# A change to a kernel

A Trainium2 kernel in raw Bass. Each change is traced through the code before it is run; then its result is given, and at the end why.

## The inputs

From the reference program:

~~~python
kernel_name = 'mk_perceiver_d1_seqx_r4_73dd31'
~~~

The reference program's inputs, by name, type and shape:

~~~text
x: float32 [1, 128, 512]
ctx_2048: float32 [1, 12544, 512]
mask_BxS2_ff1: float32 [1, 12544]
L0_xattn_Wq: float32 [512, 512]
L0_xattn_bq: float32 [512]
L0_xattn_Wk: float32 [512, 512]
L0_xattn_bk: float32 [512]
L0_xattn_Wv: float32 [512, 512]
L0_xattn_bv: float32 [512]
L0_xattn_Wqf: float32 [64, 32]
L0_xattn_Wkf: float32 [64, 32]
L0_xattn_Wo: float32 [512, 512]
L0_xattn_bo: float32 [512]
L0_attn_w_qkv: float32 [1536, 512]
L0_attn_w_swiglu: float32 [4096, 512]
L0_attn_w_out: float32 [512, 2048]
L0_ffn_w_router: float32 [2, 512]
L0_ffn_w_fc: float32 [2, 2048, 512]
L0_ffn_w_proj: float32 [2, 512, 2048]
~~~

## The kernel

This version passes the check below. Parts that the changes do not touch are left out, as marked.

~~~python
import concourse.bass as bass
from concourse import mybir
from contextlib import ExitStack
P = 128
D = 512
KC = D // P
NH = 16
HD = D // NH
FD = 64
NF = NH * FD
S_CTX = 12544
HALF = 256
# ... lines 13 to 17 left out
NT = S_CTX // P
GRP = P // HD
GF = GRP * FD
NPAIR = NF // P
# ... lines 22 to 28 left out
GK, GQ, GV = 0, 1, 2
GG, GU, GD = (3, 5, 7, 10), (4, 6, 8, 11), (9, 12, 13, 14)
GF_, GP = (15, 16, 17, 19, 21, 23, 25, 27), (18, 20, 22, 24, 26, 28, 29, 30)
NG = 31
NG_EARLY = 7
RAWS, HIS = 11, 8
EARLY = NG_EARLY * KC * D
# ... lines 36 to 45 stand in the diff
    ALU, ACT, AX = mybir.AluOpType, mybir.ActivationFunctionType, mybir.AxisListType
    ctx = ExitStack()
    with ctx:
        def sb(name, shape, dt=f32, where=ctx):
            return where.enter_context(nc.sbuf_tensor(name, shape, dt))
        def sem(name):
            return ctx.enter_context(nc.semaphore(name))
        scope = ExitStack()
        early = sb("early", [P, EARLY], f32, scope)
        scope.close()
        w_lo = [sb(f"w_lo{i}", [P, KC, D], f32r) for i in range(NG_EARLY)]
        x_sb = sb("x_sb", [P, D])
# ... lines 58 to 69 stand in the diff
        rms_eps = sb("rms_eps", [P, 1])
        ones = sb("ones", [P, PAIR])
        den = sb("den", [P, NH])
        rden = sb("rden", [P, NH])
        logit = sb("logit", [P, 8])
        w_router = sb("w_router", [P, KC, 2])
        phase = ExitStack()
# ... lines 77 to 84 left out
        keys_2 = sb("keys_2", [P, 2, NPAIR, CHUNK], f32r, phase)
        fb = sb("fb", [P, 2, 2, P], f32, phase)
        kf = sb("kf", [P, 2, NPAIR, P], f32, phase)
        kf_2 = sb("kf_2", [P, 2, NPAIR, 2, P], f32r, phase)
        v_2 = sb("v_2", [P, 2, NPAIR, 2, PAIR], f32r, phase)
        phase.close()
        kv_parts = sb("kv_parts", [P, NPAIR, 2, P])
        kv_k = sb("kv_k", [P, NPAIR, PAIR])
        ksum_k = sb("ksum_k", [P, NPAIR, PAIR])
# ... lines 94 to 102 left out
        x1 = sb("x1", [P, D])
        eq = sb("eq", [P, D])
        w_hi = [sb("w_hi0", [P, KC, D], f32r)]
        gate = sb("gate", [P, 2, D])
        hid = sb("hid", [P, 2, D])
        w_hi.append(sb("w_hi1", [P, KC, D], f32r))
        w_o = sb("w_o", [P, KC, D])
        w_hi.append(sb("w_hi2", [P, KC, D], f32r))
        raw_x = []
        def raw_slot(i):
            scope = ExitStack()
            raw_x.append(sb(f"raw{i}", [P, KC, D], f32, scope))
            scope.close()
# ... lines 116 to 118 left out
        w_hi += [sb("w_hi3", [P, KC, D], f32r), sb("w_hi4", [P, KC, D], f32r)]
        raw_slot(9)
        w_hi += [sb(f"w_hi{i}", [P, KC, D], f32r) for i in (5, 6, 7)]
        raw_slot(10)
        z1 = hid[:, 0, :]
        act_T = hid[:, 1, :].rearrange("p (k t) -> p k t", k=KC)
        def raw(g):
            r = g % RAWS
            if r < NG_EARLY:
                return early[:, r * KC * D:(r + 1) * KC * D].rearrange("p (k n) -> p k n", k=KC)
# ... lines 129 to 134 stand in the diff
        def staged(at, n):
            return early[:, STAGE + at:STAGE + at + n]
        wq = staged(0, KC * D).rearrange("p (k n) -> p k n", k=KC)
        wk_raw = staged(KC * D, KC * D).rearrange("p (m k n) -> p m k n", m=KC, k=KC)
        ctx_raw_b = early[:, 0:KC * HALF].rearrange("p (k t) -> p k t", k=KC)
        wv_raw = staged(2 * KC * D, KC * D).rearrange("p (k n) -> p k n", k=KC)
# ... lines 141 to 148 left out
        v_bank = bank("v_bank")
        f_ps = [bank("f_ps0"), bank("f_ps1")]
        kv_ps = ctx.enter_context(nc.psum_tensor("kv_ps", [P, NPAIR, 2, P], f32))
        kv_bank = [kv_ps[:, 2 * b:2 * b + 2, :, :].rearrange("p a b c -> p (a b c)") for b in range(4)]
        k_first = [k_bank, v_bank, kv_bank[2], kv_bank[3]]
        k_ps, v_ps = [k_bank[:, :], v_bank[:, :]], [kv_bank[1], kv_bank[2]]
# ... lines 155 to 161 stand in the diff
        ctxa_loaded = [sem("ctxa_loaded0"), sem("ctxa_loaded1")]
        bdk_loaded = sem("bdk_loaded")
        bias_loaded = sem("bias_loaded")
        wq_loaded = sem("wq_loaded")
        wv_loaded = sem("wv_loaded")
        mask_loaded = sem("mask_loaded")
# ... lines 168 to 208 left out
        kf_lo_ready = sem("kf_lo_ready")
# ... lines 210 to 224 left out
        o_done = sem("o_done")
        squares_ready = sem("squares_ready")
        gateq_ready = sem("gateq_ready")
        expk_ready = sem("expk_ready")
        wval_ready = sem("wval_ready")
        cum_done = sem("cum_done")
# ... lines 231 to 237 stand in the diff
        w_hi_ready = sem("w_hi_ready")
        w_lo_pool = sem("w_lo_pool")
        w_lo_dve = sem("w_lo_dve")
        group_used = sem("group_used")
        half_done = sem("half_done")
        wr_hi_ready = sem("wr_hi_ready")
# ... lines 244 to 249 left out
        wk_parts = [slice(0, 1), slice(1, 2), slice(2, 4)]
        ctx0_parts = [(ctx_raw, slice(0, 2), 0), (ctx_raw, slice(2, 4), 0), (ctx_raw_b, slice(0, 2), HALF),
                      (ctx_raw_b, slice(2, 4), HALF)]
        def wait_loaded(eng, g):
            r = g % RAWS
            if g < NG_EARLY:
                eng.wait_ge(early_loaded, 16 * NPIECE)
# ... lines 257 to 265 stand in the diff
        def _(sp):
            def load_wk(i):
                sp.dma_start(wk_raw[:, wk_parts[i], :, :], wk_in[:, wk_parts[i], :, :]).then_inc(wk_loaded[i], 16)
            load_wk(0)
            for b in range(2):
                ks = ctx0_parts[b][1]
                sp.dma_start(ctx_raw[:, ks, :], ctx_in[0, :, ks, :]).then_inc(ctxa_loaded[b], 16)
# ... lines 273 to 300 left out
            def load_group(g):
                sp.dma_start(raw(g).rearrange("p (h k) n -> p h (k n)", h=2),
                             stream_in[2 * g:2 * g + 2, :, :].rearrange("h p f -> p h f")).then_inc(slot_loaded[g % RAWS], 16)
            sp.wait_ge(v_done, NT)
            sp.dma_start(w_o[:, :, :], wo_in).then_inc(wo_loaded, 16)
            sp.wait_ge(f_done, JOBS * NT)
            load_group(7)
            load_group(8)
            sp.wait_ge(kv_done, NT + 1)
# ... lines 310 to 312 left out
            for g in range(RAWS, NG):
                sp.wait_ge(group_used, g - RAWS + 1)
                load_group(g)
            for b in range(2):
                cols = slice(b * D // 2, (b + 1) * D // 2)
                sp.wait_ge(out_ready, b + 1)
                sp.dma_start(out[0, :, cols], hid[:, 0, cols]).then_inc(out_stored, 16)
            sp.wait_ge(out_stored, 32)
        @block.gpsimd
        def _(pool):
            pool.memset(half[:, :], -0.5).then_inc(consts_set, 1)
            pool.memset(ones[:, :], 1.0).then_inc(consts_set, 1)
            pool.memset(ksum_acc[:, :], 0.0).then_inc(consts_set, 1)
# ... lines 326 to 329 left out
            def split_ctx_low(g, s, t, raw=ctx_raw):
                pool.wait_ge(ctx_hi_ready, g - TILES + 1)
                cols = slice(t * P, (t + 1) * P)
                pool.tensor_tensor(ctx_lo[:, s, :, cols], raw[:, :, t % 2 * P:(t % 2 + 1) * P],
                                   ctx_hi[:, s, :, cols].bitcast(f32), ALU.subtract).then_inc(ctx_lo_ready, 1)
            def add_features(n, t, first=False):
                pool.wait_ge(kf_ready, n + 1)
                pool.wait_ge(consts_set, 3) if first else pool.wait_ge(ksum_added, n)
                pool.tensor_tensor(ksum_acc[:, :].rearrange("p (j f) -> p j f", f=P),
                                   ksum_acc[:, :].rearrange("p (j f) -> p j f", f=P), kf[:, t % 2, :, :], ALU.add)\
# ... lines 340 to 349 left out
            pool.tensor_tensor(wv_lo[:, KC // 2:KC, :], wv_raw[:, KC // 2:KC, :],
                               wv_hi[:, KC // 2:KC, :].bitcast(f32), ALU.subtract).then_inc(wv_lo_ready, 1)
            for t in range(TILES):
                split_ctx_low(TILES + t, 1, t, (ctx_raw, ctx_raw_b)[t // 2])
            for t in range(TILES):
                split_ctx_low(2 * TILES + t, 0, t)
                add_features(t, t, first=t == 0)
# ... lines 357 to 359 left out
            period(LAST - 3, 1)
            period(LAST - 2, 0, splits=LAST_TILES)
            period(LAST - 1, 1, splits=0)
            pool.wait_ge(k_done, KC * (LAST + 1))
            pool.memset(kv_k[:, :, :], 0.0).then_inc(kv_zero, 1)
            pool.memset(ksum_k[:, :, :], 0.0).then_inc(kv_zero, 1)
# ... lines 366 to 391 stand in the diff
            act.activation(stat[:, 31:32], half[:, :], ACT.Copy)
            act.dma_start(bias_cols[:, 0:KC], bq_in).then_inc(bias_loaded, 16)
            act.dma_start(bias_cols[:, KC:2 * KC], bk_in).then_inc(bias_loaded, 16)
            act.dma_start(bdk, bdk_in).then_inc(bdk_loaded, 16)
            act.dma_start(bdq, bdq_in).then_inc(wq_loaded, 16)
            act.dma_start(mask[:, :], mask_in).then_inc(mask_loaded, 16)
# ... lines 398 to 400 left out
            def split_tile_high(s, t, raw=ctx_raw):
                act.activation(ctx_hi[:, s, :, t * P:(t + 1) * P], raw[:, :, t % 2 * P:(t % 2 + 1) * P], ACT.Copy)\
                   .then_inc(ctx_hi_ready, 1)
            def keys_high(c, s, m, src, n):
                act.wait_ge(k_done, KC * c + m + 1)
                for h in range(2):
                    rows = slice(PAIR * h, PAIR * (h + 1))
                    act.activation(keys_2[rows, s, 2 * m + h, 0:n], src[rows, 0:n], ACT.Identity,
                                   bias=bias_cols[rows, KC + m:KC + m + 1]).then_inc(k_hi_ready, 1)
            def values_high(n, t, first, bank=v_bank):
                act.wait_ge(v_done, n + 1)
                if not first:
                    act.wait_ge(kv_done, n - 1)
                act.activation(v_2[:, t % 2, :, 0, :], bank[:, :].rearrange("p (j e) -> p j e", e=PAIR),
                               ACT.Copy).then_inc(v_hi_ready, 1)
            def features_share(n, i, first):
                job = JOBS * n + i
                act.wait_ge(f_done, job + 1)
                if not (first and i < 2):
                    act.wait_ge(fsum_ready, job - 1)
                act.activation(fb[:, i % 2, :, :], f_ps[i % 2][:, :].rearrange("p (j x f) -> p j x f", j=2, x=2)
                               [:, :, 1, :], ACT.Copy).then_inc(fb_ready, 1)
            def features_high(n, t):
                act.wait_ge(kf_ready, n + 1)
                act.activation(kf_2[:, t % 2, :, 0, :], kf[:, t % 2, :, :], ACT.Copy).then_inc(kf_hi_ready, 1)
            def features_high_last(b):
                act.wait_ge(kf_ready, NT + b)
                js = slice(b * NPAIR // 2, (b + 1) * NPAIR // 2)
                act.activation(kf_2[:, 1, js, 0, :], kf[:, 1, js, :], ACT.Copy).then_inc(kf_hi_ready, 1)
            def tile(n, t, first=False, keys=(), splits=()):
                features_share(n, 0, first and t == 0)
                if not (first and t == 0):
                    features_high(n - 1, t - 1)
                features_share(n, 1, first and t == 0)
                values_high(n, t, first)
# ... lines 436 to 453 left out
            def split_wk_high(i):
                act.wait_ge(wk_loaded[i], 16)
                act.activation(wk_hi[:, wk_parts[i], :, :], wk_raw[:, wk_parts[i], :, :], ACT.Copy).then_inc(wk_hi_ready, 1)
            def split_ctx0_high(i):
                raw, ks, at = ctx0_parts[i]
                act.activation(ctx_hi[:, 0, ks, at:at + HALF], raw[:, ks, :], ACT.Copy).then_inc(ctx0_hi_ready, 1)
# ... lines 460 to 469 left out
            act.activation(bd[:, 0, :], bdk, ACT.Copy).then_inc(bd_hi_ready, 1)
            act.wait_ge(bias_loaded, 32)
            for m in range(KC):
                keys_high(0, 0, m, k_first[m], CHUNK)
                if m == 0:
                    act.wait_ge(wv_loaded, 16)
                    act.activation(wv_hi[:, :, :], wv_raw, ACT.Copy).then_inc(wv_hi_ready, 1)
# ... lines 477 to 483 left out
            for t in range(TILES):
                tile(t, t, first=t < 2, keys=((1, 1, t, k_bank, CHUNK),), splits=((4 + t // 2, 0, t),))
            with act.Fori(1, LAST - 3, 2) as c:
                period(c, 1)
                period(c + 1, 0)
            period(LAST - 3, 1)
            period(LAST - 2, 0, splits=LAST_TILES)
# ... lines 491 to 503 stand in the diff
            weight_half(0, 0)
            tile_last(NT - 1, 1)
            weight_half(0, 1)
            for b in range(2):
                features_high_last(b)
# ... lines 509 to 511 left out
            for h in range(2):
                rows, cols = slice(FD * h, FD * (h + 1)), slice(HD * h, HD * (h + 1))
                last = act.activation(ksum_k[rows, :, cols],
                                      v_bank[rows, :].rearrange("p (j e) -> p j e", e=PAIR)[:, :, cols], ACT.Copy)
            last.then_inc(ksum_ready, 1)
            act.wait_ge(kv_done, NT)
            for b in range(2):
                act.activation(kv_parts[:, 2 * b:2 * b + 2, :, :], kv_ps[:, 2 * b:2 * b + 2, :, :], ACT.Copy)\
                   .then_inc(kv_left[0], 1)
            act.wait_ge(den_done, 1)
            act.activation(den[:, :], den_ps[:, :].rearrange("p (h e) -> p h e", h=NH)[:, :, 0], ACT.Copy)\
               .then_inc(den_left, 1)
            weight_half(1, 1)
            act.wait_ge(v_done, NT)
            act.wait_ge(f_done, JOBS * NT)
            for g in (2, 3, 4):
                weight_high(g)
            act.wait_ge(kv_done, NT + 1)
            for g in (5, 6):
                weight_high(g)
            def turned_high(n):
                for b in range(2):
# ... lines 534 to 547 stand in the diff
            act.wait_ge(rms_ready, 1)
            act.activation(wexp, k_ps[1], ACT.Exp, scale=stat[:, 10:11]).then_inc(expk_ready, 1)
            act.wait_ge(group_used, GQ + 1)
# ... lines 551 to 562 stand in the diff
                act.wait_ge(group_used, GG[n] + 1)
# ... lines 564 to 589 stand in the diff
                if n >= 2:
                    act.wait_ge(hid_ready, nd + n - 1)
                act.activation(gate[:, n % 2, :], k_ps[n % 2], ACT.Copy, scale=0.5)\
                   .then_inc(fc_half_ready, 1)
            act.wait_ge(logit_neg_ready, 1)
# ... lines 595 to 605 stand in the diff
                pe.matmul(out_ps, st_lo, mv_hi, start=start, stop=False, **kw)
                pe.matmul(out_ps, st_hi, mv_lo, start=False, stop=False, **kw)
                return pe.matmul(out_ps, st_hi, mv_hi, start=False, stop=stop, **kw)
            def keys_0(m, b, first=False):
                cols = slice(b * HALF, (b + 1) * HALF)
                for k in range(KC):
                    if first and k % 2 == 0:
                        pe.wait_ge(ctx0_lo_ready, 2 * b + k // 2 + 1)
                    last = three(k_first[m][:, cols], wk_hi[:, m, k, :], wk_lo[:, m, k, :], ctx_hi[:, 0, k, cols],
                                 ctx_lo[:, 0, k, cols], k == 0, k == KC - 1)
# ... lines 616 to 638 left out
            def values_last(n, s, t, jobs):
# ... lines 640 to 642 left out
                for k in range(KC):
                    value_step(n, s, t, k, k_bank if t else v_bank)
                    feature_job(*jobs[k])
                    if t == 1 and k in (1, 2):
                        if k == 1:
                            pe.wait_ge(v_lo_ready, NT - 1)
                            pe.wait_ge(ksum_added, NT - LAST_TILES)
                        feature_sums(0, k - 1)
            def values_0(jobs):
# ... lines 652 to 658 left out
                for j in range(NPAIR):
                    last = pe.matmul(kv_bank[j // 4][:, (j % 4) * P:(j % 4 + 1) * P], bdq[:, (j % 2) * P:(j % 2 + 1) * P],
# ... lines 661 to 665 left out
            def feature_job(c, s, n, t, i, first=False):
                if t == 0:
                    pe.wait_ge(k_lo_ready, 2 * (KC * c + i + 1))
                if not (first and t == 0 and i < 2):
                    pe.wait_ge(fsum_ready, JOBS * n + i - 1)
                for j in (2 * i, 2 * i + 1):
                    last = pe.matmul(f_ps[i % 2][:, (j % 2) * 2 * P:(j % 2 + 1) * 2 * P],
# ... lines 673 to 675 left out
            def key_values(n, t, first=False):
                pe.wait_ge(v_lo_ready, n + 1)
                pe.wait_ge(kf_lo_ready, n + 1)
                for j in range(NPAIR):
                    last = key_value(j, t, first and j % 2 == 0, False)
# ... lines 681 to 686 left out
            def feature_sums(part, b):
                for j in range(b * NPAIR // 2, (b + 1) * NPAIR // 2):
                    last = pe.matmul(v_bank[:, j * PAIR:(j + 1) * PAIR],
                                     kf[:, part - 1, j, :] if part else ksum_acc[:, j * P:(j + 1) * P], ones[:, :],
                                     start=part == 0 and j == 0, stop=part == LAST_TILES, skip_group_check=True)
                return last
            def period_0():
                for t in range(TILES):
# ... lines 695 to 703 left out
                    if t > 0:
                        key_values(t - 1, t + 1, first=t == 1)
# ... lines 706 to 712 left out
            def period_last(c, s):
# ... lines 714 to 719 left out
                for b in range(2):
                    pe.wait_ge(kf_ready, NT + b)
                    last = feature_sums(2, b)
                last.then_inc(ksumT_done, 1)
                pe.wait_ge(v_lo_ready, NT)
                for b in range(2):
                    pe.wait_ge(kf_lo_ready, NT + b)
                    for j in range(b * NPAIR // 2, (b + 1) * NPAIR // 2):
# ... lines 728 to 733 left out
            def transposes(ps, src):
                for k in range(KC):
                    last = pe.transpose(ps[:, k * P:(k + 1) * P], src[:, k * P:(k + 1) * P], ident[:, :])
# ... lines 737 to 741 left out
                    last = pe.matmul(o_ps[b], act_T[:, k, :], w_o[:, k, b * D // 2:(b + 1) * D // 2], start=k == 0,
                                     stop=k == KC - 1)
                last.then_inc(o_done, 1)
            def wait_low(g, h):
                if (g, h) in DVE_PIECES:
                    pe.wait_ge(w_lo_dve, DVE_PIECES.index((g, h)) + 1)
# ... lines 748 to 758 stand in the diff
                        wait_low(g, k // 2)
                    pe.matmul(ps, x[:, k, :], low(g)[:, k, cols], start=False, stop=False)
            def lo_hi(g, ps, x, cols, stop, turned=0):
# ... lines 762 to 768 stand in the diff
                hi_hi(g, ps, act_hi, full, True, turned)
                hi_lo(g, ps, act_hi, full)
                lo_hi(g, ps, act_lo, full, True, turned).then_inc(group_used, 1)
            pe.wait_ge(consts_set, 3)
            keep_warm(3, ksum_acc[:, 0:P], ksum_acc[:, 0:D])
            for m in range(KC):
# ... lines 775 to 777 left out
            for m in range(KC):
                keys_0(m, 1, m == 0)
                if m == 0:
                    pe.wait_ge(ident_loaded, 16)
                    pe.wait_ge(z0_ready, 2)
                    transposes(f_ps[0], z0).then_inc(z0T_done, 1)
            pe.wait_ge(z0T_ready, 1)
            pe.wait_ge(wq_loaded, 32)
            for m in range(KC):
                for k in range(KC):
                    last = pe.matmul(f_ps[1][:, m * P:(m + 1) * P], wq[:, k, m * P:(m + 1) * P],
# ... lines 789 to 800 left out
            for j in range(NPAIR):
                last = pe.matmul(den_ps[:, j * PAIR:(j + 1) * PAIR], qf_T[:, j, :], ksum_k[:, j, :], start=True, stop=True)
            last.then_inc(den_done, 1)
            for part in range(2):
                for b in range(2):
                    pe.wait_ge(kv_left[b], part + 1)
                    for j in (4 * b + 2 * part, 4 * b + 2 * part + 1):
                        for x in range(2):
                            last = pe.matmul(f_ps[b][:, (j % 4) * P:(j % 4 + 1) * P], kv_parts[:, j, x, :], ident[:, :],
# ... lines 810 to 812 left out
            for j in range(NPAIR):
                if j % 4 == 0:
                    pe.wait_ge(kv_k_ready[j // 4], 1)
                last = pe.matmul(num_ps[:, j * PAIR:(j + 1) * PAIR], qf_T[:, j, :], kv_k[:, j, :],
                                 start=True, stop=True)
            last.then_inc(num_done, 1)
            def turn(n, src, ps):
                for b in range(2):
                    pe.wait_ge(act_ready, 2 * n - 1 + b)
                    for k in (0, 1):
                        last = pe.transpose(ps[b][:, k * P:(k + 1) * P], src[:, (2 * b + k) * P:(2 * b + k + 1) * P],
# ... lines 824 to 832 left out
            group(GK, k_ps[1], 2)
            group(GQ, k_ps[0])
            pe.wait_ge(tail_small_loaded, 16 * 4)
            pe.wait_ge(expk_ready, 1)
            pe.matmul(f_ps[0][:, :], tri[:, :], wexp, start=True, stop=True).then_inc(cum_done, 1)
            group(GV, v_ps[0])
            pe.wait_ge(wval_ready, 1)
            pe.matmul(f_ps[1][:, :], tri[:, :], wval, start=True, stop=True).then_inc(cum_done, 1)
            turn(3, att, turn_ps)
            def hidden_turn(n):
                pe.wait_ge(hid_ready, n + 1)
# ... lines 844 to 859 stand in the diff
            for n in range(nd + 2):
                if n < nd:
                    if n >= 2:
                        pe.wait_ge(hid_ready, n - 1)
                    group(GG[n], k_ps[n % 2], 0 if n else 3)
                    group(GU[n], v_ps[n % 2])
# ... lines 866 to 872 stand in the diff
                if n == 0:
                    hi_hi(GF_[0], k_ps[0], act_hi, full, True, 4)
                    hi_lo(GF_[0], k_ps[0], act_hi, full)
                    pe.wait_ge(actT_ready, 8)
                    pe.wait_ge(wr_ready, 1)
                    for k in range(KC):
# ... lines 879 to 881 left out
                    last.then_inc(logit_done, 1)
                    lo_hi(GF_[0], k_ps[0], act_lo, full, True).then_inc(group_used, 1)
                elif n < 2 * nd:
                    if n >= 2:
                        pe.wait_ge(hid_ready, nd + n - 1)
                    group(GF_[n], k_ps[n % 2])
# ... lines 888 to 894 stand in the diff
            def link(ins):
                links[0] += 1
                ins.then_inc(chain, 1)
                dve.wait_ge(chain, links[0])
            halves = [slice(0, D // 2), slice(D // 2, D)]
            def moments_of(src):
                link(dve.bn_stats(stat[:, 0:6], src))
                link(dve.bn_aggr(stat[:, 6:8], stat[:, 0:6]))
                dve.tensor_scalar(stat[:, 8:9], stat[:, 7:8], LN_EPS, None, ALU.add).then_inc(var_ready, 1)
            def normed(n, dst, src, ready):
                dve.wait_ge(rstd_ready, n)
                for cols in halves:
                    dve.tensor_scalar(dst[:, cols], src[:, cols], stat[:, 6:7], stat[:, 8:9],
                                      ALU.subtract, ALU.mult).then_inc(ready, 1)
            def keys_low(c, s, m, src, n):
                for h in range(2):
                    dve.wait_ge(k_hi_ready, 2 * (KC * c + m) + h + 1)
                    rows, other = slice(PAIR * h, PAIR * (h + 1)), slice(PAIR * (1 - h), PAIR * (2 - h))
                    dve.scalar_tensor_tensor(
                        out=keys_2[other, s, 2 * m + h, 0:n], in0=src[rows, 0:n],
                        scalar=bias_cols[rows, KC + m:KC + m + 1],
                        in1=keys_2[rows, s, 2 * m + h, 0:n].bitcast(f32), op0=ALU.add, op1=ALU.subtract)\
                       .then_inc(k_lo_ready, 1)
            def values_low(n, t, bank=v_bank):
                dve.wait_ge(v_hi_ready, n + 1)
                dve.tensor_tensor(v_2[:, t % 2, :, 1, :], bank[:, :].rearrange("p (j e) -> p j e", e=PAIR),
                                  v_2[:, t % 2, :, 0, :].bitcast(f32), ALU.subtract).then_inc(v_lo_ready, 1)
            def features_sum(n, t, i, first):
                if i == 0 and not first:
                    dve.wait_ge(ksum_added, n - 1)
                    dve.wait_ge(kf_lo_ready, n - 1)
                dve.wait_ge(fb_ready, JOBS * n + i + 1)
                dve.tensor_tensor(kf[:, t % 2, 2 * i:2 * i + 2, :],
                                  f_ps[i % 2][:, :].rearrange("p (j x f) -> p j x f", j=2, x=2)[:, :, 0, :],
                                  fb[:, i % 2, :, :], ALU.add).then_inc(fsum_ready, 1)
# ... lines 930 to 934 left out
            def features_low(n, t):
                dve.wait_ge(kf_hi_ready, n + 1)
                dve.tensor_tensor(kf_2[:, t % 2, :, 1, :], kf[:, t % 2, :, :], kf_2[:, t % 2, :, 0, :].bitcast(f32),
                                  ALU.subtract)\
                   .then_inc(kf_lo_ready, 1)
            def features_low_last(b):
                js = slice(b * NPAIR // 2, (b + 1) * NPAIR // 2)
                dve.wait_ge(kf_hi_ready, NT + b)
                dve.tensor_tensor(kf_2[:, 1, js, 1, :], kf[:, 1, js, :], kf_2[:, 1, js, 0, :].bitcast(f32),
                                  ALU.subtract).then_inc(kf_lo_ready, 1)
            def masked_features_last(b):
                js = slice(b * NPAIR // 2, (b + 1) * NPAIR // 2)
                dve.tensor_scalar(kf[:, 1, js, :], kf[:, 1, js, :], 0.0, mask[:, NT - 1:NT], ALU.max, ALU.mult)\
                   .then_inc(kf_ready, 1)
            def tile(n, t, first=False, keys=()):
                features_sum(n, t, 0, first)
                if not (first and t == 0):
                    features_low(n - 1, t - 1)
                features_sum(n, t, 1, False)
                if first and t == 0:
# ... lines 955 to 974 left out
            def queries_out():
                for b in range(2):
                    dve.wait_ge(qf_done, b + 1)
                    dve.tensor_scalar(qf_T[:, 4 * b:4 * b + 4, :], kv_bank[b].rearrange("p (k t) -> p k t", k=4),
                                      0.0, None, ALU.max).then_inc(qf_ready, 1)
            def wk_low(i):
                dve.wait_ge(wk_hi_ready, i + 1)
                dve.tensor_tensor(wk_lo[:, wk_parts[i], :, :], wk_raw[:, wk_parts[i], :, :],
                                  wk_hi[:, wk_parts[i], :, :].bitcast(f32), ALU.subtract).then_inc(wk_lo_ready, 1)
            def ctx0_low(i):
                raw, ks, at = ctx0_parts[i]
                dve.wait_ge(ctx0_hi_ready, i + 1)
                dve.tensor_tensor(ctx_lo[:, 0, ks, at:at + HALF], raw[:, ks, :],
                                  ctx_hi[:, 0, ks, at:at + HALF].bitcast(f32), ALU.subtract).then_inc(ctx0_lo_ready, 1)
# ... lines 989 to 999 left out
            dve.tensor_tensor(bd[:, 1, :], bdk, bd[:, 0, :].bitcast(f32), ALU.subtract)\
# ... lines 1001 to 1004 left out
            dve.tensor_copy(z0_T, f_ps[0][:, :].rearrange("p (k t) -> p k t", k=KC)).then_inc(z0T_ready, 1)
            dve.wait_ge(wv_hi_ready, 1)
            dve.tensor_tensor(wv_lo[:, 0:KC // 2, :], wv_raw[:, 0:KC // 2, :],
                              wv_hi[:, 0:KC // 2, :].bitcast(f32), ALU.subtract).then_inc(wv_lo_ready, 1)
# ... lines 1009 to 1011 left out
            for m in range(KC):
                last = dve.tensor_scalar(q_T[:, m, :], f_ps[1][:, m * P:(m + 1) * P], bias_cols[:, m:m + 1],
                                         None, ALU.add)
# ... lines 1015 to 1017 left out
            for t in range(TILES):
                tile(t, t, first=t < 2, keys=((1, 1, t, k_bank, CHUNK),))
# ... lines 1020 to 1023 left out
            period(LAST - 2, 0)
            period(LAST - 1, 1, keys=HALF)
            for t in range(LAST_TILES):
                tile_last(NT - LAST_TILES + t, t)
            dve.wait_ge(fsum_ready, JOBS * NT)
            for b in range(2):
# ... lines 1030 to 1039 stand in the diff
                parts = f_ps[b][:, :].rearrange("p (j x e) -> p j e x", j=4, x=2)
                for h in range(2):
                    rows, cols = slice(FD * h, FD * (h + 1)), slice(HD * h, HD * (h + 1))
                    last = dve.tensor_reduce(kv_k[rows, 4 * b:4 * b + 4, cols], parts[rows, :, cols, :], AX.X, ALU.add)
                last.then_inc(kv_k_ready[b], 1)
            dve.wait_ge(den_left, 1)
            link(dve.tensor_scalar(rden[:, :], den[:, :], DEN_EPS, None, ALU.add))
            link(dve.reciprocal(rden[:, :], rden[:, :]))
            def by_head(a):
                return a.rearrange("p (h e) -> p h e", h=NH)
            def per_head(a):
                return a.unsqueeze(2).to_broadcast([P, NH, HD])
            dve.wait_ge(bv_den_ready, 1)
            dve.wait_ge(num_done, 1)
            link(dve.tensor_tensor(att[:, :], num_ps, att[:, :], ALU.add))
            for b in range(2):
# ... lines 1056 to 1064 stand in the diff
                    if n == 1:
                        dve.wait_ge(actT_done, b + 1)
                        dve.tensor_copy(act_T[:, ks, :], src).then_inc(actT_ready, 1)
                    else:
                        dve.wait_ge(act_hi_ready, 2 * (n - 2) + b + 1)
                        dve.tensor_tensor(act_lo[:, ks, :], src, act_hi[:, ks, :].bitcast(f32), ALU.subtract)\
                           .then_inc(actT_ready, 1)
            turned(1)
            link(dve.tensor_tensor(x1[:, :], x_sb[:, :], bo[:, :], ALU.add))
            def centered(ps, wait):
                for b, cols in enumerate(halves):
                    wait(b)
                    link(dve.tensor_tensor(x1[:, cols], x1[:, cols], ps[b], ALU.add))
                    link(dve.bn_stats(moments[:, b, :], x1[:, cols]))
# ... lines 1079 to 1084 stand in the diff
            dve.tensor_scalar(rms_eps[:, :], stat[:, 9:10], RMS_EPS, None, ALU.mult).then_inc(var_ready, 1)
            turned(2)
            dve.wait_ge(rstd_ready, 2)
            link(dve.tensor_scalar(z1, x1[:, :], stat[:, 6:7], stat[:, 8:9], ALU.subtract, ALU.mult))
            link(dve.tensor_tensor(x1[:, :], x1[:, :], z1, ALU.add))
# ... lines 1090 to 1096 stand in the diff
            dve.wait_ge(group_used, GV + 1)
            dve.scalar_tensor_tensor(out=wval, in0=v_ps[0], scalar=stat[:, 9:10], in1=wexp, op0=ALU.mult, op1=ALU.mult)\
               .then_inc(wval_ready, 1)
            dve.wait_ge(gateq_ready, 1)
            link(dve.tensor_tensor(rcum, rcum, eq[:, :], ALU.mult))
            dve.wait_ge(cum_done, 2)
            for cols in halves:
# ... lines 1104 to 1121 stand in the diff
                    if b == 0:
                        dve.wait_ge(half_done, 1 if g == GD[-1] else 2)
# ... lines 1124 to 1132 stand in the diff
            dve.wait_ge(logit_done, 1)
            dve.wait_ge(rstd_ready, 3)
            dve.tensor_tensor(stat[:, 13:14], stat[:, 8:9], stat[:, 8:9], ALU.mult)
            link(dve.tensor_scalar(logit[:, 0:2], v_ps[0][:, 0:2], stat[:, 8:9], None, ALU.mult))
            link(dve.tensor_reduce(logit[:, 2:3], logit[:, 0:2], AX.X, ALU.max))
            dve.tensor_scalar(logit[:, 2:3], logit[:, 2:3], -1.0, None, ALU.mult).then_inc(logit_neg_ready, 1)
            dve.wait_ge(expl_ready, 1)
            link(dve.tensor_reduce(logit[:, 5:6], logit[:, 3:5], AX.X, ALU.add))
            link(dve.reciprocal(logit[:, 5:6], logit[:, 5:6]))
            link(dve.tensor_scalar(logit[:, 3:5], logit[:, 3:5], logit[:, 5:6], stat[:, 13:14], ALU.mult, ALU.mult))
            link(dve.tensor_tensor(logit[:, 6:7], logit[:, 3:4], logit[:, 4:5], ALU.is_ge))
            link(dve.tensor_scalar(logit[:, 7:8], logit[:, 6:7], -1.0, 1.0, ALU.mult, ALU.add))
            link(dve.tensor_tensor(logit[:, 6:8], logit[:, 6:8], logit[:, 3:5], ALU.mult))
            for n in range(2 * nd):
                e = n // nd
                dve.wait_ge(fc_half_ready, n + 1)
                h = gate[:, n % 2, :]
# ... lines 1150 to 1159 stand in the diff
def kernel(**inputs):
    import numpy as np
    import concourse.bacc as bacc
    from concourse.bass_utils import run_bass_kernel_spmd
    a = {k: np.asarray(v) for k, v in inputs.items()}
    def by_in(w):
# ... lines 1166 to 1177 left out
    stream = [None] * NG
    for gs, ws in (((GQ, GK, GV), [by_in(w) for w in (wq, wk, wv)]),
                   (GG, [by_in(w) for w in np.split(w_g, len(GG))]), (GU, [by_in(w) for w in np.split(w_u, len(GU))]),
                   (GD, [w_out[:, n * KC:(n + 1) * KC] for n in range(len(GD))]), (GF_, fc), (GP, proj)):
        for g, w in zip(gs, ws):
            stream[g] = w.reshape(P, 2, PIECE).transpose(1, 0, 2)
    arrays = {
        "x": a["x"][0],
        "ctx": a["ctx_2048"][0].reshape(NH_CTX, HALF, KC, P).transpose(0, 3, 2, 1),
        "mask": a["mask_BxS2_ff1"][0].reshape(NT, P).T,
# ... lines 1188 to 1210 left out
~~~

## The check

Each version is built for the chip and then run in the instruction-level simulator with its race detector on. The run must end, and the outputs must be finite and agree with the reference within bounds. A version can fail by a data race, a semaphore race, a deadlock, NaN or inf, wrong values, a read of memory that it has not written, or a refusal by the build. The simulator fills memory that was never written with NaN and refuses most reads of bytes that still belong to an earlier tile.

## Change 1, to the kernel above

~~~diff
--- before.py
+++ after.py
@@ -36,10 +36,9 @@
 PIECE = 1024
 NPIECE = EARLY // PIECE
 STAGE = EARLY - 8 * PIECE
-POOL_PIECES = [(g, h) for g in range(NG_EARLY) for h in range(2)] + [(g, 1) for g in range(NG_EARLY, NG)]
-EXPERT_HIGH = [(23,), (24,), (25, 26), (27,), (28, 29), (30,), (), ()]
-POOL_LN3 = POOL_PIECES.index((17, 1))
-DVE_PIECES = [(g, 0) for g in range(NG_EARLY, NG)]
+SPLIT = [GK, GQ, GV, GG[0], GU[0], GG[1], GU[1], GG[2], GU[2], GG[3], GU[3], *GF_]
+POOL_PIECES = [(GG[0], 0), (GG[0], 1)]
+DVE_PIECES = [(g, h) for g in SPLIT for h in range(2) if (g, h) not in POOL_PIECES]
 def perceiver_kernel(nc, x_in, ctx_in, mask_in, wq_in, bq_in, wk_in, bk_in, wv_in, bv_in, bdq_in, bdk_in,
                      bo_in, wo_in, wr_in, stream_in, ident_in, tri_in, out):
     f32, f32r = mybir.dt.float32, mybir.dt.float32r
@@ -58,12 +57,9 @@
         ident = sb("ident", [P, P])
         mask = sb("mask", [P, NT])
         bias_cols = sb("bias_cols", [P, 2 * KC])
-        scope = ExitStack()
-        qf_T = sb("qf_T", [P, NPAIR, P], f32, scope)
-        ksum_acc = sb("ksum_acc", [P, NF], f32, scope)
-        scope.close()
-        hid_hi = [sb(f"hid_hi{i}", [P, KC, P], f32r) for i in range(2)]
-        hid_lo = [sb(f"hid_lo{i}", [P, KC, P], f32r) for i in range(2)]
+        qf_T = sb("qf_T", [P, NPAIR, P])
+        ksum_acc = sb("ksum_acc", [P, NF])
+        hid_T2 = [ksum_acc[:, i * D:(i + 1) * D].rearrange("p (k t) -> p k t", k=KC) for i in range(2)]
         stat = sb("stat", [P, 32])
         moments = sb("moments", [P, 2, 6])
         half = sb("half", [P, 1])
@@ -129,6 +125,8 @@
             return raw_x[r - NG_EARLY][:, :, :]
         def low(g):
             return w_lo[g % RAWS]
+        def high(g):
+            return w_hi[SPLIT.index(g) % HIS]
         wexp = kv_parts[:, 0:2, :, :].rearrange("p j x f -> p (j x f)")
         wval = kv_parts[:, 2:4, :, :].rearrange("p j x f -> p (j x f)")
         rcum = kv_parts[:, 4:6, :, :].rearrange("p j x f -> p (j x f)")
@@ -155,7 +153,7 @@
         turn_ps = [kv_bank[3], f_ps[1]]
         o_ps = [v_bank[:, 0:D // 2], kv_bank[1][:, 0:D // 2]]
         num_ps, den_ps = kv_bank[0], v_bank
-        down_ps, half_ps = kv_bank[0], [kv_bank[3][:, 0:D // 2], f_ps[1][:, 0:D // 2]]
+        half_ps = [kv_bank[0][:, 0:D // 2], kv_bank[3][:, 0:D // 2]]
         x_loaded = sem("x_loaded")
         ident_loaded = sem("ident_loaded")
         wk_loaded = [sem(f"wk_loaded{i}") for i in range(3)]
@@ -231,7 +229,6 @@
         gateg_ready = sem("gateg_ready")
         hid_ready = sem("hid_ready")
         hidT_done = sem("hidT_done")
-        hidT_hi_ready = sem("hidT_hi_ready")
         hidT_ready = sem("hidT_ready")
         act_hi_ready = sem("act_hi_ready")
         slot_loaded = [sem(f"slot_loaded{i}") for i in range(RAWS)]
@@ -257,9 +254,9 @@
             else:
                 eng.wait_ge(slot_loaded[r], 16 * (g // RAWS + (r >= NG_EARLY)))
         def low_half(eng, g, h):
-            eng.wait_ge(w_hi_ready, 2 * g + h + 1)
+            eng.wait_ge(w_hi_ready, 2 * SPLIT.index(g) + h + 1)
             ks = slice(2 * h, 2 * h + 2)
-            return eng.tensor_tensor(low(g)[:, ks, :], raw(g)[:, ks, :], w_hi[g % HIS][:, ks, :].bitcast(f32),
+            return eng.tensor_tensor(low(g)[:, ks, :], raw(g)[:, ks, :], high(g)[:, ks, :].bitcast(f32),
                                      ALU.subtract)
         block = ctx.enter_context(nc.Block())
         @block.sync
@@ -366,26 +363,21 @@
             def low_pieces(a, b):
                 for g, h in POOL_PIECES[a:b]:
                     low_half(pool, g, h).then_inc(w_lo_pool, 1)
-            pool.wait_ge(kf_lo_ready, NT + 1)
-            low_pieces(0, 2)
             pool.wait_ge(tail_small_loaded, 16 * 4)
             pool.wait_ge(den_left, 1)
             pool.tensor_tensor(att[:, :].rearrange("p (h e) -> p h e", h=NH),
                                bv[:, :].rearrange("p (h e) -> p h e", h=NH),
                                den[:, :].unsqueeze(2).to_broadcast([P, NH, HD]), ALU.mult).then_inc(bv_den_ready, 1)
-            low_pieces(2, 6)
             rstd(2, 8, 2)
             for i in range(2):
-                low_pieces(6 + i, 7 + i)
                 pool.wait_ge(squares_ready, i + 1)
                 pool.tensor_tensor(stat[:, 10 + i:11 + i], stat[:, 10 + i:11 + i], rms_eps[:, :], ALU.add)\
                     .then_inc(square_eps, 1)
                 pool.wait_ge(square_eps, i + 1)
                 pool.tensor_tensor(stat[:, 10 + i:11 + i], stat[:, 10 + i:11 + i], half[:, 0:1], ALU.pow)\
                     .then_inc(rms_ready, 1)
-            low_pieces(8, POOL_LN3)
+                low_pieces(i, i + 1)
             rstd(3, 8, 1)
-            low_pieces(POOL_LN3, len(POOL_PIECES))
         @block.scalar
         def _(act):
             act.wait_ge(consts_set, 1)
@@ -491,13 +483,13 @@
             period(LAST - 1, 1, splits=0, keys=HALF)
             def weight_high(g):
                 wait_loaded(act, g)
-                if g >= HIS:
-                    act.wait_ge(group_used, g - HIS + 1)
+                if SPLIT.index(g) >= HIS:
+                    act.wait_ge(group_used, SPLIT[SPLIT.index(g) - HIS] + 1)
                 for h in range(2):
                     weight_half(g, h)
             def weight_half(g, h):
                 ks = slice(2 * h, 2 * h + 2)
-                act.activation(w_hi[g % HIS][:, ks, :], raw(g)[:, ks, :], ACT.Copy).then_inc(w_hi_ready, 1)
+                act.activation(high(g)[:, ks, :], raw(g)[:, ks, :], ACT.Copy).then_inc(w_hi_ready, 1)
             act.wait_ge(early_loaded, 16 * NPIECE)
             tile_last(NT - 2, 0)
             act.wait_ge(v_done, TILES * LAST)
@@ -534,14 +526,10 @@
                     act.wait_ge(actT_done, 2 * n - 1 + b)
                     act.activation(act_hi[:, 2 * b:2 * b + 2, :], turn_ps[b][:, 0:2 * P].rearrange("p (k t) -> p k t", k=2),
                                    ACT.Copy).then_inc(act_hi_ready, 1)
-            def hidden_high(n):
-                act.wait_ge(hidT_done, n + 1)
-                act.activation(hid_hi[n % 2][:, :, :], f_ps[n % 2][:, :].rearrange("p (k t) -> p k t", k=KC), ACT.Copy)\
-                   .then_inc(hidT_hi_ready, 1)
             turned_high(2)
             act.wait_ge(tail_small_loaded, 16 * 4)
             act.activation(wr_hi[:, :, :], w_router[:, :, :], ACT.Copy).then_inc(wr_hi_ready, 1)
-            weight_high(7)
+            weight_high(GG[2])
             act.wait_ge(group_used, GK + 1)
             act.activation(eq[:, :], k_ps[1], ACT.Square, scale=D ** -0.5, accum_out=stat[:, 10:11])\
                .then_inc(squares_ready, 1)
@@ -551,12 +539,12 @@
             act.wait_ge(squares_ready, 1)
             act.activation(eq[:, :], k_ps[0], ACT.Square, scale=D ** -0.5, accum_out=stat[:, 11:12])\
                .then_inc(squares_ready, 1)
-            weight_high(8)
+            weight_high(GU[2])
             act.wait_ge(squares_ready, 2)
             act.wait_ge(rms_ready, 2)
             act.activation(eq[:, :], k_ps[0], ACT.Sigmoid, scale=stat[:, 11:12]).then_inc(gateq_ready, 1)
-            weight_high(9)
-            weight_high(10)
+            weight_high(GG[3])
+            weight_high(GU[3])
             turned_high(3)
             nd = DFF // D
             for n in range(nd):
@@ -564,26 +552,8 @@
                 if n >= 2:
                     act.wait_ge(hid_ready, n - 1)
                 act.activation(gate[:, n % 2, :], k_ps[n % 2], ACT.Sigmoid).then_inc(gateg_ready, 1)
-                if n == 0:
-                    weight_high(11)
-                    weight_high(12)
-                if n == 1:
-                    weight_high(13)
-                    hidden_high(0)
-                    weight_high(14)
-                if n == 2:
-                    weight_high(15)
-                    hidden_high(1)
-                    weight_high(16)
-                    weight_high(17)
-                if n == 3:
-                    weight_high(18)
-                    hidden_high(2)
-                    weight_high(19)
-                    weight_high(20)
-                    hidden_high(3)
-            weight_high(21)
-            weight_high(22)
+                for g in GF_[2 * n:2 * n + 2]:
+                    weight_high(g)
             turned_high(4)
             def expert_high(n):
                 act.wait_ge(group_used, GF_[n] + 1)
@@ -595,11 +565,6 @@
             act.activation(logit[:, 3:5], logit[:, 0:2], ACT.Exp, bias=logit[:, 2:3]).then_inc(expl_ready, 1)
             for n in range(2 * nd):
                 expert_high(n)
-                if n >= 1:
-                    hidden_high(nd + n - 1)
-                for g in EXPERT_HIGH[n]:
-                    weight_high(g)
-            hidden_high(3 * nd - 1)
         @block.tensor
         def _(pe):
             def three(out_ps, st_hi, st_lo, mv_hi, mv_lo, start, stop, **kw):
@@ -748,11 +713,11 @@
                 else:
                     pe.wait_ge(w_lo_pool, POOL_PIECES.index((g, h)) + 1)
             def hi_hi(g, ps, x, cols, start, turned=0):
-                pe.wait_ge(w_hi_ready, 2 * g + 2)
+                pe.wait_ge(w_hi_ready, 2 * SPLIT.index(g) + 2)
                 for k in range(KC):
                     if turned and k % 2 == 0:
                         pe.wait_ge(act_hi_ready, 2 * (turned - 2) + 1 + k // 2)
-                    pe.matmul(ps, x[:, k, :], w_hi[g % HIS][:, k, cols], start=start and k == 0, stop=False)
+                    pe.matmul(ps, x[:, k, :], high(g)[:, k, cols], start=start and k == 0, stop=False)
             def hi_lo(g, ps, x, cols):
                 for k in range(KC):
                     if k % 2 == 0:
@@ -762,7 +727,7 @@
                 for k in range(KC):
                     if turned and k % 2 == 0:
                         pe.wait_ge(actT_ready, 2 * turned - 1 + k // 2)
-                    last = pe.matmul(ps, x[:, k, :], w_hi[g % HIS][:, k, cols], start=False, stop=stop and k == KC - 1)
+                    last = pe.matmul(ps, x[:, k, :], high(g)[:, k, cols], start=False, stop=stop and k == KC - 1)
                 return last
             full = slice(0, D)
             def group(g, ps, turned=0):
@@ -844,16 +809,15 @@
                 if n >= 2:
                     pe.wait_ge(hidT_ready, n - 1)
                 transposes(f_ps[n % 2], hid[:, n % 2, :]).then_inc(hidT_done, 1)
-            def hidden_down(n, g, first, before_last, last_one):
-                x_hi, x_lo = hid_hi[n % 2], hid_lo[n % 2]
-                pe.wait_ge(hidT_hi_ready, n + 1)
-                for b in range(2) if last_one else (0,):
-                    ps, cols = (half_ps[b], slice(b * D // 2, (b + 1) * D // 2)) if last_one else (down_ps, full)
-                    hi_hi(g, ps, x_hi, cols, first or last_one)
-                    hi_lo(g, ps, x_hi, cols)
-                    pe.wait_ge(hidT_ready, n + 1)
-                    last = lo_hi(g, ps, x_lo, cols, before_last or last_one)
-                    if last_one and b == 0:
+            def hidden_down(n, g, first, last_one):
+                w = raw(g)
+                wait_loaded(pe, g)
+                pe.wait_ge(hidT_ready, n + 1)
+                for b, k in ([(b, k) for b in range(2) for k in range(KC)] if last_one else
+                             [(b, k) for k in range(KC) for b in range(2)]):
+                    last = pe.matmul(half_ps[b], hid_T2[n % 2][:, k, :], w[:, k, b * D // 2:(b + 1) * D // 2],
+                                     start=first and k == 0, stop=last_one and k == KC - 1)
+                    if last_one and (b, k) == (0, KC - 1):
                         last.then_inc(half_done, 1)
                 last.then_inc(group_used, 1)
             nd = DFF // D
@@ -866,7 +830,7 @@
                 if 1 <= n <= nd:
                     hidden_turn(n - 1)
                 if n >= 2:
-                    hidden_down(n - 2, GD[n - 2], n == 2, n == nd, n == nd + 1)
+                    hidden_down(n - 2, GD[n - 2], n == 2, n == nd + 1)
             keep_warm(1)
             turn(4, att, turn_ps)
             for n in range(2 * nd + 2):
@@ -888,7 +852,7 @@
                 if 1 <= n <= 2 * nd:
                     hidden_turn(nd + n - 1)
                 if n >= 2:
-                    hidden_down(nd + n - 2, GP[n - 2], n == 2, n == 2 * nd, n == 2 * nd + 1)
+                    hidden_down(nd + n - 2, GP[n - 2], n == 2, n == 2 * nd + 1)
         @block.vector
         def _(dve):
             links = [0]
@@ -1030,10 +994,15 @@
                 masked_features_last(b)
             for b in range(2):
                 features_low_last(b)
+            def low_pieces(a, b):
+                for g, h in DVE_PIECES[a:b]:
+                    low_half(dve, g, h).then_inc(w_lo_dve, 1)
+            low_pieces(0, 1)
             dve.wait_ge(kv_done, NT + 1)
             for b in (2, 3):
                 dve.tensor_copy(kv_parts[:, 2 * b:2 * b + 2, :, :], kv_ps[:, 2 * b:2 * b + 2, :, :])\
                    .then_inc(kv_left[1], 1)
+            low_pieces(1, 2)
             dve.wait_ge(kv_zero, 2)
             for b in range(2):
                 dve.wait_ge(kvT_done, b + 1)
@@ -1056,9 +1025,6 @@
                 a = by_head(att[:, :])[:, b * NH // 2:(b + 1) * NH // 2, :]
                 dve.tensor_tensor(a, a, per_head(rden[:, :])[:, b * NH // 2:(b + 1) * NH // 2, :], ALU.mult)\
                    .then_inc(act_ready, 1)
-            def low_pieces(a, b):
-                for g, h in DVE_PIECES[a:b]:
-                    low_half(dve, g, h).then_inc(w_lo_dve, 1)
             def turned(n):
                 for b in range(2):
                     ks, src = slice(2 * b, 2 * b + 2), turn_ps[b][:, 0:2 * P].rearrange("p (k t) -> p k t", k=2)
@@ -1079,6 +1045,7 @@
                 link(dve.bn_aggr(stat[:, 6:8], moments[:, :, :].rearrange("p b s -> p (b s)")))
                 for cols in halves:
                     dve.tensor_scalar(att[:, cols], x1[:, cols], stat[:, 6:7], None, ALU.subtract).then_inc(act_ready, 1)
+            low_pieces(2, 3)
             centered(o_ps, lambda b: dve.wait_ge(o_done, b + 1))
             dve.tensor_scalar(stat[:, 8:9], stat[:, 7:8], LN_EPS, None, ALU.add)
             link(dve.tensor_scalar(stat[:, 9:10], stat[:, 7:8], 1.0 + RMS_EPS, RMS_EPS * LN_EPS, ALU.mult, ALU.add))
@@ -1090,7 +1057,7 @@
             dve.wait_ge(wr_hi_ready, 1)
             dve.tensor_tensor(wr_lo[:, :, :], w_router[:, :, :], wr_hi[:, :, :].bitcast(f32), ALU.subtract)\
                .then_inc(wr_ready, 1)
-            low_pieces(0, 1)
+            low_pieces(3, 6)
             dve.wait_ge(cum_done, 1)
             link(dve.tensor_scalar(rcum, f_ps[0][:, :], CUM_EPS, None, ALU.add))
             link(dve.reciprocal(rcum, rcum))
@@ -1104,18 +1071,17 @@
                 dve.tensor_tensor(att[:, cols], f_ps[1][:, cols], rcum[:, cols], ALU.mult).then_inc(act_ready, 1)
             turned(3)
             def hidden_turned(n):
-                dve.wait_ge(hidT_hi_ready, n + 1)
-                dve.tensor_tensor(hid_lo[n % 2][:, :, :], f_ps[n % 2][:, :].rearrange("p (k t) -> p k t", k=KC),
-                                  hid_hi[n % 2][:, :, :].bitcast(f32), ALU.subtract).then_inc(hidT_ready, 1)
+                dve.wait_ge(hidT_done, n + 1)
+                dve.tensor_copy(hid_T2[n % 2], f_ps[n % 2][:, :].rearrange("p (k t) -> p k t", k=KC)).then_inc(hidT_ready, 1)
             nd = DFF // D
-            low_pieces(1, 2)
+            low_pieces(6, 10)
             for n in range(nd):
                 dve.wait_ge(gateg_ready, n + 1)
                 e = gate[:, n % 2, :]
                 link(dve.tensor_tensor(e, k_ps[n % 2], e, ALU.mult))
                 dve.wait_ge(group_used, GU[n] + 1)
                 dve.tensor_tensor(hid[:, n % 2, :], v_ps[n % 2], e, ALU.mult).then_inc(hid_ready, 1)
-                low_pieces(2 + 2 * n, 4 + 2 * n)
+                low_pieces(10 + 4 * n, 14 + 4 * n)
                 hidden_turned(n)
             def half_wait(g):
                 def wait(b):
@@ -1124,9 +1090,6 @@
                     else:
                         dve.wait_ge(group_used, g + 1)
                 return wait
-            dve.wait_ge(group_used, GD[-2] + 1)
-            link(dve.tensor_tensor(x1[:, :], x1[:, :], down_ps, ALU.add))
-            low_pieces(10, 11)
             centered(half_ps, half_wait(GD[-1]))
             dve.tensor_scalar(stat[:, 8:9], stat[:, 7:8], LN_EPS, None, ALU.add).then_inc(var_ready, 1)
             turned(4)
@@ -1150,10 +1113,8 @@
                 link(dve.tensor_tensor(h, k_ps[n % 2], h, ALU.max))
                 dve.scalar_tensor_tensor(out=hid[:, n % 2, :], in0=h, scalar=logit[:, 6 + e:7 + e], in1=h,
                                          op0=ALU.mult, op1=ALU.mult).then_inc(hid_ready, 1)
-                low_pieces(11 + 2 * n, 13 + 2 * n)
+                low_pieces(26 + 2 * n, 28 + 2 * n)
                 hidden_turned(nd + n)
-            dve.wait_ge(group_used, GP[-2] + 1)
-            link(dve.tensor_tensor(x1[:, :], x1[:, :], down_ps, ALU.add))
             for b, cols in enumerate(halves):
                 half_wait(GP[-1])(b)
                 dve.tensor_tensor(hid[:, 0, cols], x1[:, cols], half_ps[b], ALU.add).then_inc(out_ready, 1)
~~~

### Trace

1. Hunks in order.
   - Constants: `SPLIT` (19 groups), `POOL_PIECES` (2), `DVE_PIECES` (36) replace the old lists.
   - Buffers: `qf_T` and `ksum_acc` leave the shared scope; `hid_hi`/`hid_lo` go; `hid_T2` views `ksum_acc`.
   - `high(g)` indexes `w_hi` by SPLIT position.
   - PSUM: `down_ps` goes; `half_ps` moves to `kv_bank[0]` and `kv_bank[3]`, 256 columns each.
   - `hidT_hi_ready` goes; `low_half` waits by SPLIT position.
   - Pool: low pieces cut to two. Act: `weight_high` only for SPLIT groups.
   - PE: `hidden_down` reads raw fp32 weights and `hid_T2`, two accumulation groups over all n.
   - DVE: more low pieces; `hidden_turned` becomes a copy.

2. SPLIT order. GK=0, GQ=1, GV=2, GG[0]=3, GU[0]=4, 5, 6, 7, 8, 10, 11, then 15, 16, 17, 19, 21, 23, 25, 27. Positions: 0..8 equal g; 10→9, 11→10, 15→11, 16→12, 17→13, 19→14, 21→15, 23→16, 25→17, 27→18. The Act order is 0 to 6 (including `weight_half(0,0)`, `(0,1)`, `(1,1)` and the left-out middle), then 7, 8, 10, 11, then `GF_[0:8]` in pairs for n=0..3. This matches SPLIT, so `2*pos+h+1` counts hold.

3. DVE pieces. POOL has (3,0),(3,1). DVE_PIECES: 0:(0,0), 1:(0,1), 2:(1,0), 3:(1,1), 4:(2,0), 5:(2,1), 6:(4,0), 7:(4,1), 8,9:g5, 10,11:g6, 12,13:g7, 14,15:g8, 16,17:g10, 18,19:g11, 20,21:15, 22,23:16, 24,25:17, 26,27:19, 28,29:21, 30,31:23, 32,33:25, 34,35:27. Calls: 0-1, 1-2, 2-3, 3-6, 6-10, `10+4n` for n=0..3 covers 10..26, then `26+2n` for n=0..7; 26..36 ends at n=4, later slices empty. All 36 are issued once, in order.

4. Does a low write wait for the previous reader of `w_lo[g % RAWS]`? Slot 4: g4, then 15. Slot 5: 5, 16. Slot 6: 6, 17. Slot 8: 8, 19. Slot 10: 10, 21. Slot 0: 0, 11. Slot 1: 1, 23. Slot 3: 3, 25. Slot 5: 16, 27. `w_lo` early list has 7, with more in left-out lines. Low of 15 waits `w_hi_ready` ≥ 23, and Act's `weight_high(15)` first waits `slot_loaded[4]`, itself issued after `group_used >= 5`. The raw reload of g needs `group_used >= g-10`, which is use of g−11. For 23 in slot 1, group 12 is between and has no low. Ordered.

5. Does raw reload wait for every raw reader? `group_used` for g−11 rises after PE used the group; PE's lo pass needed DVE's or Pool's low and Act's high. Down groups are read raw by PE, whose last matmul increments. PE consumption order must equal group order: GG0,GU0 (3,4); n=1: 5,6; n=2: 7,8, GD0=9; n=3: 10,11, GD1=12; n=4: 13; n=5: 14. Then 15; 16; n=2: 17, GP0=18; 19,20; 21,22; 23,24; 25,26; 27,28; 29; 30. Monotone, so counts `g+1` remain right.

6. `w_hi` reuse. Position p waits `group_used >= SPLIT[p-8]+1`: g8 waits GK, g10 waits GQ, g11 waits GV, 15 waits 3, 16 waits 4, 17 waits 5, 19 waits 6, 21 waits 7, 23 waits 8, 25 waits 10, 27 waits 11. Can these deadlock inside Act's n loop? At n=3 Act has passed gateg for GG[3]=10 (`group_used >= 11`), then requires 21's raw slot 10 loaded. Slots for 19 and 21: SP loads group 19 after group_used≥9 and 21 after ≥11. For n=3, `GF_[6:8]` = 25, 27.

7. Group 25 needs SP's load after `group_used >= 15`, so group 14, GD[3], must be used. Group 27 needs `group_used >= 17`: group 16, `GF_[1]`, must be used. Act issues `weight_high(27)` inside the n=3 trip, before `turned_high(4)`. `wait_loaded(act, 27)`: 27 % 11 = 5, below `NG_EARLY`, so `slot_loaded[5] >= 16*2`.

8. Does group 16 depend on what Act does afterwards? PE's use of 15 is `hi_hi(GF_[0], ..., act_hi, full, True, 4)`, waiting `act_hi_ready >= 2*(4-2)+1 = 5`. `act_hi_ready` counts: `turned_high(2)` gives 2, `turned_high(3)` gives 4, and `turned_high(4)` gives 5 and 6. `turned_high(4)` stands after the loop holding `weight_high(27)`. So PE stops at group 15, `group_used` stays at 15, and SP cannot start load 26 (needs 16) or 27 (needs 17).

9. Is the loop extent read correctly? `for g in GF_[2 * n:2 * n + 2]: weight_high(g)` is inside `for n in range(nd)`; len(GG)=4 with `group(GG[n])` for n < nd gives nd=4. So n=3 yields `GF_[6]`=25, `GF_[7]`=27. The old code had issued only through 22 before `turned_high(4)`; 22 needs `group_used >= 12`, which was reachable. Nothing after replaces it: the expert loop no longer calls `weight_high`.

10. Could `slot_loaded[5]` reach 32 otherwise? Early slots are loaded under `early_loaded`; slot 5 gets 16 by group 16 and 16 by group 27. The value for 27 is `16*(27//11 + (5>=7)) = 32`, needing load 27 itself. The cycle is real: Act waits on load 27, SP waits on `group_used` 16 (for load 26), PE waits on `act_hi_ready` 5 from Act.

11. Does an earlier cycle exist? n=0: 15 needs group 4 used; 16 needs group 5 used, which PE reaches at n=1 needing highs 5, 6, already split; `k_ps[1]` is free. n=1: 17 needs group 6; 19 needs 8. PE reaches 7, 8 at n=2 waiting `hid_ready >= 1`, from DVE n=0. DVE's `low_pieces(10,14)` needs high 6, 7, done early. Lows 14–17 come at n=1, and PE uses 8 after them: DVE n=1 needs gateg 2, issued by Act before 17. Fine. n=2: 21 needs group 10 used; GD0 needs only `hidT_ready`. Group 10 waits `hid_ready >= 2`, and Act has issued gateg for n=2. DVE's low 18,19 follows hid at n=2, and group 11 needs it; 21 needs just group 10. 23 needs group 12 used: reached through group 11 and GD1. DVE n=2 lows 18–21 include 15's, whose high is issued. Fine.

12. Other places. `half_ps` groups share two separate banks, so each `start` clears only its own. `hid_T2` reuse: the copy for n+2 follows PE's transposes, issued after `hidden_down(n)` because `hidden_turn(n+1)` precedes `hidden_down(n-1)`... For n=2, `hidT_done` 3 comes from trip 3's turn, after trip 2's down(0) in PE order, and matmuls complete in program order. `ksum_acc` is old data by then. Space: the 4 KiB `ksum_acc` and 4 KiB `qf_T` were overlaid before against 8 KiB of hid tiles, so the layout growth is small or nil; of the printed calls, the opening `keep_warm(3, ...)` reads `ksum_acc`.

13. Weighing. The certain event is a three-way wait among Act (`weight_high(27)`), SP (loads 26, 27) and PE (group 15), independent of timing. Wrong output values would need the run to pass this point. The forecast is a hang.

Verdict before the run: it deadlocks (chance of passing: 4 in 100).

### Result

The version deadlocked.

~~~text
DeadlockException: Deadlock detected!
simulate(): machine quiescent with 23 timeline(s) still parked — deadlock:
  core 0 I-1229: parked on SemWait { wait: SyncWait { sync_type: semaphore, id: 187, ant_name: Some("slot_loaded5"), wait_mode: sem_ge_imm, wait_value: Some(32), wait_reg: None }, receive_overhead_ns: 4 }
  core 0 I-161: parked on SemWait { wait: SyncWait { sync_type: semaphore, id: 196, ant_name: Some("group_used"), wait_mode: sem_ge_imm, wait_value: Some(16), wait_reg: None }, receive_overhead_ns: 0 }
  core 0 I-3161: parked on SemWait { wait: SyncWait { sync_type: semaphore, id: 181, ant_name: Some("act_hi_ready"), wait_mode: sem_ge_imm, wait_value: Some(5), wait_reg: None }, receive_overhead_ns: 29 }
  core 0 I-4354: parked on SemWait { wait: SyncWait { sync_type: semaphore, id: 181, ant_name: Some("act_hi_ready"), wait_mode: sem_ge_imm, wait_value: Some(5), wait_reg: None }, receive_overhead_ns: 7 }
[cut]
~~~

## Trying a fix

Steps 7 to 10 found it: `slot_loaded5` at 32 is the load of group 27, `group_used` at 16 gates load 26 before it, and `act_hi_ready` at 5 is `turned_high(4)`. The message is cut. Only 27 must move, behind `expert_high(1)`; 25 needs just group 14.

~~~diff
--- before.py
+++ after.py
@@ -553,5 +553,5 @@
                     act.wait_ge(hid_ready, n - 1)
                 act.activation(gate[:, n % 2, :], k_ps[n % 2], ACT.Sigmoid).then_inc(gateg_ready, 1)
-                for g in GF_[2 * n:2 * n + 2]:
+                for g in GF_[:-1][2 * n:2 * n + 2]:
                     weight_high(g)
             turned_high(4)
@@ -566,4 +566,6 @@
             for n in range(2 * nd):
                 expert_high(n)
+                if n == 1:
+                    weight_high(GF_[-1])
         @block.tensor
         def _(pe):
~~~

`expert_high(1)` waits for `group_used` 17, exactly what load 27 needs, and 27 stays last in `SPLIT`, so the counts hold. The vector engine asks for its high half only in expert trip 4, the tensor engine in trip 7, so no new cycle closes. The remaining risk is a fault the hang hid: the long accumulations in `half_ps`, the raw fp32 weights, or left-out lines such as `keep_warm`. The printed waits appear to cover these. Chance of passing: 82 in 100.

The patched version passed the check.

The patched version passed, which confirms that moving 27 alone breaks the cycle and that 25 may stay in trip n = 3; it was not run on a chip. The patch cures the fault and adds no wait. It gives up only the place of 27's split before `turned_high(4)`. "Only 27 must move, behind `expert_high(1)`" asks for more than is needed: by the printed waits, directly behind `turned_high(4)` would be late enough, since group 16 waits for nothing that the scalar queue issues after that (not run). Nor can printed waits cover left-out lines; for those only the run speaks. The two hunks were run only together. The pass leaves no sign of the hidden faults that the forecast feared.

## Why change 1 failed

The rule is in the code: one queue issues its waits in order, so a wait must be reachable without anything that stands behind it on that queue. Before the change, `EXPERT_HIGH` put the split of 27 in the trip of `expert_high(3)`, behind `turned_high(4)`. A chip would hang too; the Trainium skill's page on debugging hangs lists unsatisfiable semaphore waits as a cause (not run).

The trace in hindsight. Steps 7, 8 and 10 decided it.

Step 6 is false in "At n=3 Act has passed gateg for GG[3]=10 (`group_used >= 11`), then requires 21's raw slot 10": 21 is `GF_[4]`, taken at n = 2; n = 3 takes 25 and 27, as the step's own end says.

Step 12 is false in "`hidden_turn(n+1)` precedes `hidden_down(n-1)`": the former stands in trip n + 2, the latter in trip n + 1. Its example with trips 2 and 3 is right.

Step 9 understates the old code in "22 needs `group_used >= 12`": 12 is what the load of 22 needs, but the old `weight_high(22)` also waited `g - HIS + 1` = 15 for its `w_hi` buffer. Groups 0 to 14 supply that 15, so the step's conclusion that the old order was reachable stands.

Step 11 is false in "GD0 needs only `hidT_ready`": `hidden_down` also calls `wait_loaded(pe, g)`, and it stands behind `hidden_turn(1)` on the tensor queue. Its conclusion stands. The step found no earlier cycle, and the patched version, which leaves every split through 25 where the change put it, bears that out by passing. Step 2 rested in part on left-out lines for the early weight halves, and step 12 for what `keep_warm(1)` reads.

To carry over. When a prefetch is moved earlier on an in-order queue, compute every buffer-reuse count that the prefetch and its load wait for, and check that the consumers can reach those counts without anything the same queue issues after the prefetch.
